# A change to a kernel

A Trainium2 kernel in raw Bass. Each change is traced through the code before it is run; then its result is given, and at the end why.

## The inputs

From the reference program:

~~~python
kernel_name = 'mk_xattn_ffn_d2_seqx_r8_27bf2f'
~~~

The reference program's inputs, by name, type and shape:

~~~text
x: float32 [4, 256, 128]
ctx_1024: float32 [4, 256, 128]
L0_xattn_Wq: float32 [128, 128]
L0_xattn_bq: float32 [128]
L0_xattn_Wk: float32 [128, 128]
L0_xattn_bk: float32 [128]
L0_xattn_Wv: float32 [128, 128]
L0_xattn_bv: float32 [128]
L0_xattn_Wo: float32 [128, 128]
L0_xattn_bo: float32 [128]
L0_ffn_gate_w1: float32 [128, 128]
L0_ffn_gate_b1: float32 [128]
L0_ffn_gate_w2: float32 [8, 128]
L0_ffn_gate_b2: float32 [8]
L0_ffn_W1: float32 [512, 128]
L0_ffn_b1: float32 [512]
L0_ffn_W2: float32 [128, 512]
L0_ffn_b2: float32 [128]
L0_ffn_TW1: float32 [8, 512, 128]
L0_ffn_Tb1: float32 [8, 512]
L0_ffn_TW2: float32 [8, 128, 512]
L0_ffn_Tb2: float32 [8, 128]
L1_xattn_wq_w: float32 [128, 1024]
L1_xattn_wq_b: float32 [1024]
L1_xattn_wk_w: float32 [128, 1024]
L1_xattn_wk_b: float32 [1024]
L1_xattn_wv_w: float32 [128, 1024]
L1_xattn_wv_b: float32 [1024]
L1_xattn_mk: float32 [1, 128, 1024]
L1_xattn_mv: float32 [1, 128, 1024]
L1_xattn_wo_w: float32 [1024, 128]
L1_xattn_wo_b: float32 [128]
L1_ffn_Wr: float32 [128, 8]
L1_ffn_router_bias: float32 [8]
L1_ffn_Wg: float32 [4, 128, 64]
L1_ffn_Wu: float32 [4, 128, 64]
L1_ffn_Wd: float32 [4, 64, 128]
L1_ffn_conv_w: float32 [4, 1, 128]
L1_ffn_conv_b: float32 [128]
~~~

## The kernel

This version passes the check below. Parts that the changes do not touch are left out, as marked.

~~~python
from contextlib import ExitStack
import numpy as np
import concourse.bass as bass
from concourse import mybir
F32 = mybir.dt.float32
BF16 = mybir.dt.bfloat16
ALU = mybir.AluOpType
ACT = mybir.ActivationFunctionType
AX = mybir.AxisListType
P = 128
B, S, D = 4, 256, 128
T = B * S
NT = T // P
TB = S // P
H = 16
DK0 = D // H
DK1 = 64
MEM = 128
KT1 = (S + MEM) // P
E, F = 8, 512
J = P // E
FC = F // P
EM, EI = 4, 64
KC = 4
EPS = 1e-5
QPART = (0, 1, 0, 1, 0, 2)
KPART = (0, 0, 1, 1, 2, 0)
ST0 = len(QPART) * DK0
ST0X = ST0 + 2
PACK = {}
def _pack(name, *widths):
    at = 0
    for key, w in widths:
        PACK[key] = (name, at, w)
        at += w
    return at
N_EARLY = _pack("early", ("wk0", D), ("wv0", D), ("wq0", D), ("ident", P), ("bk0", 1), ("bq0", 1),
                ("gb1", 1), ("gb2", 1), ("b1", FC), ("bq1", H // 2), ("bk1", H // 2), ("convw", KC))
N_LATE = _pack("late", ("wo0", 4 * D), ("den_pick", 4 * H), ("den_spread", 4 * P), ("gw1", D), ("gw2", P),
               ("delta", J), ("w1", F), ("w2", FC * D), ("tb1", F), ("tb2", D), ("wgu", 2 * EM * EI),
               ("wd", 2 * D), ("wr", E), ("before", E * E))
ROWS = {}
_at = 0
for _k, _w in (("bv0", D), ("bo0", D), ("b2", D), ("bo1", D), ("convb", D), ("rb", E), ("bv1", H * DK1)):
    ROWS[_k] = (_at, _w)
    _at += _w
N_ROWS = _at
def schedule():
    units = []
    ring = [0]
    def small(kind, key, readers, banks=(0, 1)):
        units.append((kind, key, (banks[ring[0] % len(banks)],), readers))
        ring[0] += 1
# ... lines 54 to 120 left out
    for h in range(H):
        for qt in range(TB):
            small("a1", (0, h, qt), "v", wide)
    small("t1", (0,), "v", wide)
# ... lines 125 to 161 left out
def xattn_ffn_kernel(nc, x, ctx_t, early, late, rows, tw1, tw2, wq1, wk1, wv1, wo1, mem_k, mem_v, out):
    units = schedule()
    index, count, reads = {}, {}, {}
    last_of_bank, before = {}, []
# ... lines 166 to 168 left out
        before.append([last_of_bank.get(k) for k in banks])
        for k in banks:
            last_of_bank[k] = (kind, count[kind], readers)
    with ExitStack() as ctx:
        def sb(name, shape, dt=F32):
            return ctx.enter_context(nc.sbuf_tensor(name, shape, dt))
        sems = {}
        def sem(name):
            if name not in sems:
                sems[name] = ctx.enter_context(nc.semaphore(name))
            return sems[name]
        psum = ctx.enter_context(nc.psum_tensor("psum", [P, 8, 512], F32))
        r_q = sb("r_q", [P, 2 * H * S])
        r_k = sb("r_k", [P, 2 * H * S])
        r_p = sb("r_p", [P, 4096])
        r_w = sb("r_w", [P, 6144])
        r_o = sb("r_o", [P, 4096])
        r_v = sb("r_v", [P, NT * H * DK1])
        tw_sb = [r_q[:, i * 4096:(i + 1) * 4096] for i in range(2)]
        qa = [r_q[:, i * H * S:(i + 1) * H * S].rearrange("p (h s) -> p h s", h=H) for i in range(2)]
        kb = [r_k[:, i * H * S:(i + 1) * H * S].rearrange("p (h s) -> p h s", h=H) for i in range(2)]
        half_k = H * S // 2
        stack = [r_k[:, i * half_k:(i + 1) * half_k].bitcast(BF16).rearrange("p (h s) -> p h s", h=H)
                 for i in range(4)]
        q_stack, k_stack = stack[:2], stack[2:]
        p0 = r_p[:, :].rearrange("p (n j k s) -> p n j k s", n=4, j=2, k=2)
        p1 = r_p[:, 0:4 * KT1 * S].rearrange("p (n k s) -> p n k s", n=4, k=KT1)
# ... lines 196 to 201 left out
        wq1_sb, wk1_sb, wv1_sb, wo1_sb = (r_w[:, i * 1024:(i + 1) * 1024] for i in range(4))
        mem_k_sb = r_w[:, 4096:4096 + H * MEM].rearrange("p (h m) -> p h m", h=H)
        u0 = [r_o[:, i * 1024:(i + 1) * 1024] for i in range(2)]
        un0 = r_o[:, 2048:3072]
        ct1 = [r_o[:, i * 2048:(i + 1) * 2048].rearrange("p (c s) -> p c s", c=H // 2) for i in range(2)]
        ff_u = [r_o[:, i * 1024:(i + 1) * 1024] for i in range(2)]
        ff_y = [r_o[:, (2 + i) * 1024:(3 + i) * 1024] for i in range(2)]
        mem_v_sb = r_p[:, 4 * KT1 * S:4 * KT1 * S + H * DK1]
        v0 = r_v[:, 0:NT * H * 32].rearrange("p (t h e) -> p t h e", t=NT, h=H)
        v1 = r_v[:, :].rearrange("p (t n) -> p t n", t=NT)
        hid = [r_p[:, i * 256:(i + 1) * 256] for i in range(2)]
        hidt = [r_p[:, 512 + i * 256:512 + (i + 1) * 256] for i in range(2)]
        gu_t = [r_p[:, 1024 + i * 256:1024 + (i + 1) * 256] for i in range(2)]
        gu_w = [r_p[:, 1536 + i * 256:1536 + (i + 1) * 256] for i in range(2)]
        conv = r_p[:, 2560:2560 + T]
        ctx_sb = sb("ctx_sb", [P, T])
        early_sb = sb("early_sb", [P, N_EARLY])
        late_sb = sb("late_sb", [P, N_LATE])
        rows_sb = sb("rows_sb", [P, N_ROWS])
        xs = [sb("x0_sb", [P, NT, D]), sb("x1_sb", [P, NT, D]), sb("x2_sb", [P, NT, D])]
        xs.append(xs[0])
        xb = xs
        xn = sb("xn", [P, NT, D])
        xt = sb("xt", [P, T])
        stats = sb("stats", [P, NT, 6])
        mv = sb("mv", [P, NT, 2])
        veps = sb("veps", [P, NT])
        rstd = sb("rstd", [P, NT])
        minus_half = sb("minus_half", [P, NT])
        neg_max = sb("neg_max", [P, 2, TB, H])
        nm_rest = sb("nm_rest", [P, TB, H])
        nm_part = sb("nm_part", [P, TB, 2 * H], BF16)
        ident_bf = sb("ident_bf", [P, P], BF16)
        nmt0 = sb("nmt0", [2 * H, S], BF16)
        nmt1 = sb("nmt1", [H, S])
        rden1 = sb("rden1", [P, 2, S])
        rden0 = rden1[0:H, 0, :]
        ones64 = sb("ones64", [P, DK1])
        hsum = sb("hsum", [P, B])
        gate_relu = [r_p[:, b * S:(b + 1) * S] for b in range(B)]
        gcol = sb("gcol", [P, B])
        gdiag = sb("gdiag", [P, B, J])
        gwide = sb("gwide", [P, B, P])
        mb1 = sb("mb1", [P, FC, B])
        router = r_o[:, 2 * NT * E * E:2 * NT * E * E + 4 * NT * E].rearrange("p (n t e) -> p n t e", n=4, t=NT)
        cmp_gt, cmp_eq = (r_o[:, i * NT * E * E:(i + 1) * NT * E * E].rearrange("p (t i j) -> p t i j", t=NT, i=E)
                          for i in range(2))
        rank = sb("rank", [P, NT, E])
        cw_sum = sb("cw_sum", [P, 2, NT])
        stay = sb("stay", [P, NT])
        def pk(key, p=P):
            name, at, w = PACK[key]
            return (early_sb if name == "early" else late_sb)[0:p, at:at + w]
        def row(key):
            at, w = ROWS[key]
            return rows_sb[:, at:at + w]
        ident = pk("ident")
        scratch = nc.dram_tensor("parts_dram", [2, 3, P, T], BF16).ap()
        def ready(eng, kind, *key):
            n, banks = index[kind, key]
            eng.wait_ge(sem(kind + "_filled"), n)
            return banks[0]
        def bank(n, cols=slice(0, 512), parts_=slice(0, P)):
            return psum[parts_, n, cols]
        x_tiles = x.rearrange("(t p) d -> p t d", p=P)
        out_tiles = out.rearrange("(t p) d -> p t d", p=P)
        block = ctx.enter_context(nc.Block())
        @block.sync
        def _(sp):
            sp.dma_start(xs[0][:, :, :], x_tiles).then_inc(sem("x_loaded"), 16)
            sp.dma_start(ctx_sb[:, :], ctx_t).then_inc(sem("ctx_loaded"), 16)
            sp.dma_start(early_sb[:, :], early).then_inc(sem("early_loaded"), 16)
            sp.dma_start(rows_sb[:, :], rows.broadcast_to([P, N_ROWS])).then_inc(sem("rows_loaded"), 16)
            sp.dma_start(late_sb[:, :], late).then_inc(sem("late_loaded"), 16)
            for i in (1, 0):
                for n in range(3):
                    sp.wait_ge(sem(f"part{n}_ready"), 2 - i)
                    sp.dma_start(scratch[i, n], part[i][n]).then_inc(sem("parts_stored"), 16)
            sp.wait_ge(sem("parts_stored"), 6 * 16)
            sp.wait_ge(sem("stack_ones"), 1)
            def load_stacks(b):
                if b >= 2:
                    sp.wait_ge(sem("s0_filled"), index["s0", (b - 2, H // 2 - 1)][0])
                for i, to, of in ((1, k_stack[b % 2], KPART), (0, q_stack[b % 2], QPART)):
                    for g, n in enumerate(of):
                        src = scratch[i, n].rearrange("(h d) t -> d h t", d=DK0)[:, :, b * S:(b + 1) * S]
                        sp.dma_start(to[g * DK0:(g + 1) * DK0], src).then_inc(sem(f"stack_loaded{b % 2}"), 16)
            load_stacks(0)
            load_stacks(1)
            sp.dma_start(tw_sb[0], tw1).then_inc(sem("tw_loaded"), 16)
            sp.dma_start(tw_sb[1], tw2).then_inc(sem("tw_loaded"), 16)
            for w, to in ((wq1, wq1_sb), (wk1, wk1_sb), (wv1, wv1_sb), (wo1, wo1_sb)):
                sp.dma_start(to, w).then_inc(sem("w1_loaded"), 16)
            sp.dma_start(mem_k_sb[0:DK1], mem_k).then_inc(sem("w1_loaded"), 16)
            for b in range(B):
                sp.wait_ge(sem("t0_read_v"), b + 1)
                for n in range(2):
                    sp.dma_start(q_stack[b % 2][ST0 + n:ST0 + n + 1],
                                 nmt0[n * H:(n + 1) * H, :]).then_inc(sem("max0_stored"), 16)
                if b + 2 < B:
                    load_stacks(b + 2)
            sp.wait_ge(sem("y1_filled"), B)
            sp.dma_start(mem_v_sb, mem_v).then_inc(sem("memv_loaded"), 16)
            for b in range(B):
                sp.wait_ge(sem("t1_read_v"), b + 1)
                sp.dma_start(qa[b % 2][DK1:DK1 + 1], nmt1[:, :]).then_inc(sem("max1_stored"), 16)
            for t in range(NT):
                sp.wait_ge(sem("f3_read_v"), t + 1)
                sp.dma_start(out_tiles[:, t, :], xs[1][:, t, :]).then_inc(sem("out_stored"), 16)
            sp.wait_ge(sem("out_stored"), 16 * NT)
        @block.tensor
        def _(pe):
            def matmul(o, w, m, start=True, stop=True):
                return nc.tensor.matmul(o, w, m, start=start, stop=stop, skip_group_check=True)
            def k0(o, half):
                if half == 0:
                    pe.wait_ge(sem("ctx_loaded"), 16)
                    pe.wait_ge(sem("early_loaded"), 16)
                return matmul(bank(o), pk("wk0"), ctx_sb[:, half * 512:(half + 1) * 512])
            def v0_(o, half):
                for t in range(4):
                    at = half * 512 + t * P
                    mm = matmul(bank(o, slice(t * P, (t + 1) * P)), ctx_sb[:, at:at + P], pk("wv0"))
                return mm
            def transposes(layer, o, half):
                for b in range(2):
                    pe.wait_ge(sem("xn_ready"), layer * B + half * 2 + b + 1)
                    for t in range(TB):
                        n = b * TB + t
                        mm = nc.tensor.transpose(bank(o, slice(n * P, (n + 1) * P)), xn[:, half * 4 + n, :], ident)
                return mm
            def q0(o, half):
                pe.wait_ge(sem("xt0_read_a"), half + 1)
                return matmul(bank(o), pk("wq0"), xt[:, half * 512:(half + 1) * 512])
            def a0(o, b, u):
                if u == 0:
                    pe.wait_ge(sem(f"stack_loaded{b % 2}"), 12 * 16 * (b // 2 + 1))
                hp, qt = u // 2, u % 2
                for j in range(2):
                    h = 2 * hp + j
                    mm = matmul(bank(o, slice(j * S, (j + 1) * S)),
                                q_stack[b % 2][0:ST0, h, qt * P:(qt + 1) * P], k_stack[b % 2][0:ST0, h, :])
                return mm
            def t0(o, b):
                pe.wait_ge(sem("nm_part_ready"), b + 1)
                pe.wait_ge(sem("ident_ready"), 1)
                for qt in range(TB):
                    mm = nc.tensor.transpose(bank(o, slice(0, P), slice(0, 2 * H)).bitcast(BF16)[:, qt * P:(qt + 1) * P],
                                             nm_part[:, qt, :], ident_bf[:, :])
                return mm
            def s0(o, b, hp):
                if hp == 0:
                    pe.wait_ge(sem("max0_stored"), 2 * 16 * (b + 1))
                for j in range(2):
                    h = 2 * hp + j
                    for kt in range(TB):
                        mm = matmul(bank(o + j, slice(kt * S, (kt + 1) * S)),
                                    k_stack[b % 2][0:ST0X, h, kt * P:(kt + 1) * P], q_stack[b % 2][0:ST0X, h, :])
                return mm
            def o0(o, b, g):
                if b == 0 and g == 0:
                    pe.wait_ge(sem("v0_read_v"), 2)
                pe.wait_ge(sem("s0_read_a"), 8 * b + 2 * g + 2)
                for kt in range(TB):
                    for j in range(4):
                        pair = 8 * b + 2 * g + j // 2
                        mm = matmul(bank(o, slice(0, S), slice(32 * j, 32 * j + 32)),
                                    v0[:, b * TB + kt, 4 * g + j, :], p0[:, pair % 4, j % 2, kt, :],
                                    start=(kt == 0), stop=(kt == TB - 1))
                return mm
            def d0(o, b):
                if b == 0:
                    pe.wait_ge(sem("late_loaded"), 16)
                pe.wait_ge(sem("o0_read_a"), 4 * b + 4)
                for g in range(4):
                    mm = matmul(bank(o, slice(0, S), slice(0, H)), pk("den_pick")[:, g * H:(g + 1) * H],
                                u0[b % 2][:, g * S:(g + 1) * S], start=(g == 0), stop=(g == 3))
                return mm
            def e0(o, b, half):
                pe.wait_ge(sem("d0_read_v"), b + 1)
                for j in range(2):
                    g = 2 * half + j
                    mm = matmul(bank(o, slice(j * S, (j + 1) * S)), pk("den_spread", H)[:, g * P:(g + 1) * P],
                                rden0)
                return mm
            def w0(o, b):
                pe.wait_ge(sem("e0_read_v"), 2 * b + 2)
                for t in range(TB):
                    for g in range(4):
                        mm = matmul(bank(o, slice(t * P, (t + 1) * P)),
                                    un0[:, g * S + t * P:g * S + (t + 1) * P], pk("wo0")[:, g * D:(g + 1) * D],
                                    start=(g == 0), stop=(g == 3))
                return mm
            def v1_(o, t, half):
                if t == 0 and half == 0:
                    pe.wait_ge(sem("w1_loaded"), 5 * 16)
                return matmul(bank(o), ctx_sb[:, t * P:(t + 1) * P], wv1_sb[:, half * 512:(half + 1) * 512])
            def k1(o, b, c):
                return matmul(bank(o, slice(0, S)), wk1_sb[:, c * P:(c + 1) * P], ctx_sb[:, b * S:(b + 1) * S])
            def g1(o, half):
                pe.wait_ge(sem("xt1_read_a"), half + 1)
                return matmul(bank(o), pk("gw1"), xt[:, half * 512:(half + 1) * 512])
            def gc(o):
                pe.wait_ge(sem("g1_read_a"), 2)
                return matmul(bank(o, slice(0, B)), pk("gw2"), hsum[:, :])
            def mb(o):
                pe.wait_ge(sem("gc_read_v"), 1)
                for c in range(FC):
                    mm = matmul(bank(o, slice(c * B, (c + 1) * B)), pk("tb1")[:, c * P:(c + 1) * P], gcol[:, :])
                return mm
            def merge(i, o, k):
                if i == 0 and k == 0:
                    pe.wait_ge(sem("tw_loaded"), 2 * 16)
                    pe.wait_ge(sem("gdiag_ready"), 1)
                for n in range(8):
                    at = (k * 8 + n) * P if i == 0 else (n * FC + k) * P
                    mm = matmul(bank(o, slice(n * B * J, (n + 1) * B * J)), tw_sb[i][:, at:at + P],
                                gdiag[:, :, :].rearrange("p b j -> p (b j)"))
                return mm
            def u1(o, b, c2):
                if b == 0 and c2 == 0:
                    pe.wait_ge(sem("m1_read_v"), 4)
                for j in range(2):
                    c = 2 * c2 + j
                    mm = matmul(bank(o, slice(j * S, (j + 1) * S)), mw1[:, b, c * P:(c + 1) * P],
                                xt[:, b * S:(b + 1) * S])
                return mm
            def y1(o, b):
                if b == 0:
                    pe.wait_ge(sem("m2_read_v"), 4)
                pe.wait_ge(sem("ffy_ready"), b + 1)
                for t in range(TB):
                    for c in range(FC):
                        matmul(bank(o, slice(t * P, (t + 1) * P)), ff_y[b % 2][:, c * S + t * P:c * S + (t + 1) * P],
                               mw2[:, c, b, :], start=(c == 0), stop=False)
                    mm = matmul(bank(o, slice(t * P, (t + 1) * P)), gwide[:, b, :], pk("tb2"), start=False)
                return mm
            def q1(o, b, c):
                if b == 0 and c == 0:
                    pe.wait_ge(sem("xt2_read_a"), 2)
                return matmul(bank(o, slice(0, S)), wq1_sb[:, c * P:(c + 1) * P], xt[:, b * S:(b + 1) * S])
            def tops(ap):
                return ap.bitcast(BF16)[:, 1::2]
            def a1(o, b, h, qt):
                qn, kn = index["q1", (b, h // 2)][0], index["k1", (b, h // 2)][0]
                for who in ("a" if h % 2 == 0 else "v"):
                    pe.wait_ge(sem("q1_read_" + who), qn)
                    pe.wait_ge(sem("k1_read_" + who), kn)
                w = tops(qa[b % 2][0:DK1, h, qt * P:(qt + 1) * P])
                matmul(bank(o, slice(0, S)), w, tops(kb[b % 2][0:DK1, h, :]))
                return matmul(bank(o, slice(S, S + MEM)), w, tops(mem_k_sb[0:DK1, h, :]))
            def t1(o, b):
                pe.wait_ge(sem("a1_read_v"), H * TB * (b + 1))
                for qt in range(TB):
                    mm = nc.tensor.transpose(bank(o, slice(qt * P, (qt + 1) * P), slice(0, H)),
                                             neg_max[:, b % 2, qt, :], ident)
                return mm
            def s1(o, b, h):
                if h == 0:
                    pe.wait_ge(sem("max1_stored"), 16 * (b + 1))
                    pe.wait_ge(sem("kb_ones"), 1)
                for kt in range(KT1):
                    w = kb[b % 2][0:DK1 + 1, h, kt * P:(kt + 1) * P] if kt < TB else mem_k_sb[0:DK1 + 1, h, :]
                    mm = matmul(bank(o + kt // 2, slice((kt % 2) * S, (kt % 2 + 1) * S)), w,
                                qa[b % 2][0:DK1 + 1, h, :])
                return mm
            def o1(o, b, hp):
                pe.wait_ge(sem("s1_read_a"), H * b + 2 * hp + 2)
                if b == 0 and hp == 0:
                    pe.wait_ge(sem("memv_loaded"), 16)
                    pe.wait_ge(sem("ones64_ready"), 1)
                for den in range(2):
                    for kt in range(KT1):
                        for j in range(2):
                            h = 2 * hp + j
                            if den:
                                w = ones64[:, :]
                            elif kt < TB:
                                w = v1[:, b * TB + kt, h * DK1:(h + 1) * DK1]
                            else:
                                w = mem_v_sb[:, h * DK1:(h + 1) * DK1]
                            mm = matmul(bank(o, slice(den * S, (den + 1) * S), slice(j * DK1, (j + 1) * DK1)), w,
                                        p1[:, (H * b + h) % 4, kt, :], start=(kt == 0), stop=(kt == KT1 - 1))
                return mm
            def w1(o, b):
                pe.wait_ge(sem("o1_read_v"), (H // 2) * (b + 1))
                for t in range(TB):
                    for c in range(H // 2):
                        mm = matmul(bank(o, slice(t * P, (t + 1) * P)), ct1[b % 2][:, c, t * P:(t + 1) * P],
                                    wo1_sb[:, c * D:(c + 1) * D], start=(c == 0), stop=(c == H // 2 - 1))
                return mm
            def rt(o):
                pe.wait_ge(sem("xt3_read_a"), 2)
                for t in range(NT):
                    mm = matmul(bank(o, slice(t * E, (t + 1) * E)), xt[:, t * P:(t + 1) * P], pk("wr"))
                return mm
            def gu(o, t):
                return matmul(bank(o), xt[:, t * P:(t + 1) * P], pk("wgu"))
            def ht(o, t):
                pe.wait_ge(sem("hid_ready"), t + 1)
                for c in range(2):
                    mm = nc.tensor.transpose(bank(o, slice(c * P, (c + 1) * P)), hid[t % 2][:, c * P:(c + 1) * P],
                                             ident)
                return mm
            def f3(o, t):
                pe.wait_ge(sem("ht_read_a"), t + 1)
                if t == 0:
                    pe.wait_ge(sem("conv_ready"), 1)
                for c in range(2):
                    matmul(bank(o, slice(0, D)), hidt[t % 2][:, c * P:(c + 1) * P], pk("wd")[:, c * D:(c + 1) * D],
                           start=(c == 0), stop=False)
                return matmul(bank(o, slice(0, D)), conv[:, t * P:(t + 1) * P], ident, start=False)
            emit = {
                "k0": k0, "v0": v0_, "q0": q0, "a0": a0, "t0": t0, "s0": s0, "o0": o0, "d0": d0, "e0": e0, "w0": w0,
                "v1": v1_, "k1": k1, "g1": g1, "gc": gc, "mb": mb, "u1": u1, "y1": y1, "q1": q1, "a1": a1, "t1": t1,
                "s1": s1, "o1": o1, "w1": w1, "rt": rt, "gu": gu, "ht": ht, "f3": f3,
                "m1": lambda o, k: merge(0, o, k), "m2": lambda o, k: merge(1, o, k),
                "xt0": lambda o, h: transposes(0, o, h), "xt1": lambda o, h: transposes(1, o, h),
                "xt2": lambda o, h: transposes(2, o, h), "xt3": lambda o, h: transposes(3, o, h),
            }
            for (kind, key, banks, _), earlier in zip(units, before):
                for was in earlier:
                    if was:
                        for who in was[2]:
                            pe.wait_ge(sem(f"{was[0]}_read_{who}"), was[1])
                emit[kind](banks[0], *key).then_inc(sem(kind + "_filled"), 1)
        @block.scalar
        def _(act):
            def done(ins, kind):
                return ins.then_inc(sem(kind + "_read_a"), 1)
            hsum_n = 0
            for kind, key, banks, readers in units:
                if "a" not in readers:
                    continue
                o = ready(act, kind, *key)
                if kind in ("k0", "q0"):
                    i, half = (1 if kind == "k0" else 0), key[0]
                    done(nc.scalar.activation(qk_f[i][:, half * 512:(half + 1) * 512], bank(o), ACT.Identity,
                                              bias=pk("bk0" if i else "bq0")), kind)
                elif kind in ("xt0", "xt1", "xt2", "xt3"):
                    layer, half = int(kind[2]), key[0]
# ... lines 543 to 557 left out
                                               scale=float(DK0) ** -0.5)
                    ins.then_inc(sem("s0_read_a"), 1)
                elif kind == "o0":
                    b, g = key
                    if b >= 2 and g == 0:
                        act.wait_ge(sem("e0_read_v"), 2 * (b - 2) + 2)
                        act.wait_ge(sem("d0_filled"), b - 1)
                    nc.scalar.activation(u0[b % 2][:, g * S:(g + 1) * S], bank(o, slice(0, S)),
                                         ACT.Copy).then_inc(sem("o0_read_a"), 1)
                elif kind == "g1":
                    act.wait_ge(sem("o0_filled"), 4 * B)
                    for j in range(2):
                        b = 2 * key[0] + j
                        ins = nc.scalar.activation(gate_relu[b], bank(o, slice(j * S, (j + 1) * S)), ACT.Relu,
                                                   bias=pk("gb1"), accum_out=hsum[:, b:b + 1])
                    done(ins, kind)
                elif kind in ("k1", "q1"):
                    b, c = key
                    if kind == "k1" and b == 0 and c == 0:
                        act.wait_ge(sem("s0_filled"), 8 * B)
                    if kind == "q1" and b == 0 and c == 0:
                        act.wait_ge(sem("m2_filled"), 4)
                    if b >= 2:
                        act.wait_ge(sem("s1_filled"), index["s1", (b - 2, 2 * c)][0])
                    to = (kb if kind == "k1" else qa)[b % 2]
                    done(nc.scalar.activation(to[0:DK1, 2 * c, :], bank(o, slice(0, S), slice(0, DK1)), ACT.Identity,
                                              bias=pk("bk1" if kind == "k1" else "bq1")[0:DK1, c:c + 1]), kind)
                elif kind == "u1":
                    b, c2 = key
                    if b == 0 and c2 == 0:
                        act.wait_ge(sem("mb_read_v"), 1)
                        act.wait_ge(sem("w0_filled"), B)
                    if b >= 2 and c2 == 0:
                        act.wait_ge(sem("ffy_ready"), b - 1)
                    for j in range(2):
                        c = 2 * c2 + j
                        ins = nc.scalar.activation(ff_u[b % 2][:, c * S:(c + 1) * S], bank(o, slice(j * S, (j + 1) * S)),
                                                   ACT.Identity, bias=mb1[:, c, b:b + 1])
                    ins.then_inc(sem("u1_read_a"), 1)
                    if c2 == 1:
                        act.wait_ge(sem("cubic_ready"), b + 1)
                        nc.scalar.activation(ff_y[b % 2], ff_y[b % 2], ACT.Tanh,
                                             scale=0.7978845608028654).then_inc(sem("tanh_ready"), 1)
                elif kind == "s1":
                    b, h = key
                    n = H * b + h
                    if n >= 4:
                        act.wait_ge(sem("o1_filled"), (n - 4) // 2 + 1)
                    elif n == 0:
                        act.wait_ge(sem("y1_filled"), B)
                    nc.scalar.activation(p1[:, n % 4].rearrange("p k s -> p (k s)"),
                                         psum[:, o:o + 2, :].rearrange("p a n -> p (a n)")[:, 0:KT1 * S], ACT.Exp,
                                         scale=float(DK1) ** -0.5).then_inc(sem("s1_read_a"), 1)
                elif kind == "rt":
                    nc.scalar.activation(router[:, 0].rearrange("p t e -> p (t e)"), bank(o, slice(0, NT * E)),
                                         ACT.Tanh, scale=0.5).then_inc(sem("rt_read_a"), 1)
                elif kind == "gu":
                    t = key[0]
                    if t == 0:
                        act.wait_ge(sem("o1_filled"), B * H // 2)
                    if t >= 2:
                        act.wait_ge(sem("gu_read_v"), t - 1)
                    nc.scalar.activation(gu_t[t % 2], bank(o, slice(0, 256)), ACT.Tanh,
                                         scale=0.5).then_inc(sem("gu_read_a"), 1)
                elif kind == "ht":
                    t = key[0]
                    if t >= 2:
                        act.wait_ge(sem("f3_filled"), t - 1)
                    nc.scalar.activation(hidt[t % 2], bank(o, slice(0, 256)), ACT.Copy).then_inc(sem("ht_read_a"), 1)
        @block.gpsimd
        def _(pool):
            steps = [0]
            def then(ins):
                steps[0] += 1
                ins.then_inc(sem("pool_step"), 1)
                pool.wait_ge(sem("pool_step"), steps[0])
            then(nc.gpsimd.memset(k_stack[0][0:64], 1.0))
            nc.gpsimd.memset(k_stack[1][0:64], 1.0).then_inc(sem("stack_ones"), 1)
            pool.wait_ge(sem("stack_ones"), 1)
            then(nc.gpsimd.memset(minus_half[:, :], -0.5))
            for i in range(2):
                then(nc.gpsimd.memset(kb[i][DK1:DK1 + 1], 1.0))
            def inverse_root(layer, b):
                if layer * B + b:
                    pool.wait_ge(sem("rstd_ready"), layer * B + b)
                t = slice(b * TB, (b + 1) * TB)
                pool.wait_ge(sem("mv_ready"), layer * B + b + 1)
                then(nc.gpsimd.tensor_scalar(veps[:, t], mv[:, t, 1], EPS, None, ALU.add))
                nc.gpsimd.tensor_tensor(rstd[:, t], veps[:, t], minus_half[:, t], ALU.pow).then_inc(sem("rstd_ready"), 1)
            for b in range(B):
                inverse_root(0, b)
            for i in (1, 0):
                n = 1 - i
                pool.wait_ge(sem("k0_read_a" if i else "q0_read_a"), 2)
                pool.wait_ge(sem("part0_ready"), n + 1)
                if n:
                    pool.wait_ge(sem("part2_ready"), n)
                nc.gpsimd.tensor_tensor(rest, qk_f[i], part[i][0], ALU.subtract).then_inc(sem("rest_ready"), 1)
                pool.wait_ge(sem("part1_ready"), n + 1)
                nc.gpsimd.tensor_tensor(part[i][2], rest, part[i][1], ALU.subtract).then_inc(sem("part2_ready"), 1)
            pool.wait_ge(sem("parts_stored"), 6 * 16)
            pool.wait_ge(sem("part2_ready"), 2)
            nc.gpsimd.memset(mem_k_sb[DK1:DK1 + 1], 1.0).then_inc(sem("kb_ones"), 1)
            pool.wait_ge(sem("kb_ones"), 1)
            pool.wait_ge(sem("rows_loaded"), 16)
            def add_bias(layer, b, key, value=None):
                for t in range(b * TB, (b + 1) * TB):
                    ins = nc.gpsimd.tensor_tensor(xb[layer][:, t, :], xs[layer][:, t, :], row(key), ALU.add)
                ins.then_inc(sem("bias_added"), 1)
            for b in range(B):
                pool.wait_ge(sem("xn_ready"), b + 1)
                add_bias(0, b, "bo0")
            for b in range(B):
                inverse_root(1, b)
                pool.wait_ge(sem("xn_ready"), B + b + 1)
                add_bias(1, b, "b2")
            def square(b):
                pool.wait_ge(sem("u1_read_a"), 2 * b + 2)
                if b >= 2:
                    pool.wait_ge(sem("y1_filled"), b - 1)
                nc.gpsimd.tensor_tensor(ff_y[b % 2], ff_u[b % 2], ff_u[b % 2], ALU.mult).then_inc(sem("square_ready"), 1)
            square(0)
            for b in range(B):
                if b + 1 < B:
                    square(b + 1)
                inverse_root(2, b)
                pool.wait_ge(sem("xn_ready"), 2 * B + b + 1)
                add_bias(2, b, "bo1")
            for b in range(B):
                inverse_root(3, b)
                pool.wait_ge(sem("xn_ready"), 3 * B + b + 1)
                add_bias(3, b, "convb")
        @block.vector
        def _(dve):
            steps = [0]
            def then(ins):
                steps[0] += 1
                ins.then_inc(sem("vector_step"), 1)
                dve.wait_ge(sem("vector_step"), steps[0])
            def signal(ins, kind):
                return ins.then_inc(sem(kind + "_read_v"), 1)
            def moments(layer, b):
                src = xs[layer]
                for t in range(b * TB, (b + 1) * TB):
                    ins = nc.vector.bn_stats(stats[:, t, :], src[:, t, :])
                then(ins)
                for t in range(b * TB, (b + 1) * TB):
                    ins = nc.vector.bn_aggr(mv[:, t, :], stats[:, t, :])
                ins.then_inc(sem("mv_ready"), 1)
            def normalise(layer, b):
                dve.wait_ge(sem("rstd_ready"), layer * B + b + 1)
                if layer:
                    dve.wait_ge(sem(f"xt{layer - 1}_filled"), 2)
                for t in range(b * TB, (b + 1) * TB):
                    ins = nc.vector.tensor_scalar(xn[:, t, :], xs[layer][:, t, :], mv[:, t, 0:1], rstd[:, t:t + 1],
                                                  ALU.subtract, ALU.mult)
                ins.then_inc(sem("xn_ready"), 1)
            def two_parts(i):
                n = 1 - i
                dve.wait_ge(sem("k0_read_a" if i else "q0_read_a"), 2)
                nc.vector.tensor_copy(part[i][0], qk_f[i]).then_inc(sem("part0_ready"), 1)
                dve.wait_ge(sem("rest_ready"), n + 1)
                nc.vector.tensor_copy(part[i][1], rest).then_inc(sem("part1_ready"), 1)
            nc.vector.memset(ones64[:, :], 1.0).then_inc(sem("ones64_ready"), 1)
            then(nc.vector.memset(v0[:, :, :, :].rearrange("p t h e -> p (t h e)"), 1.0))
            dve.wait_ge(sem("x_loaded"), 16)
            for b in range(B):
                moments(0, b)
            for b in range(B):
                normalise(0, b)
            dve.wait_ge(sem("early_loaded"), 16)
            nc.vector.tensor_copy(ident_bf[:, :], ident).then_inc(sem("ident_ready"), 1)
            two_parts(1)
            dve.wait_ge(sem("rows_loaded"), 16)
            def cubic(b):
                u, y = ff_u[b % 2], ff_y[b % 2]
                dve.wait_ge(sem("square_ready"), b + 1)
                then(nc.vector.tensor_scalar(y, y, 0.044715, 1.0, ALU.mult, ALU.add))
                nc.vector.tensor_tensor(y, y, u, ALU.mult).then_inc(sem("cubic_ready"), 1)
                dve.wait_ge(sem("tanh_ready"), b + 1)
                nc.vector.scalar_tensor_tensor(y, y, 1.0, u, ALU.add, ALU.mult).then_inc(sem("ffy_ready"), 1)
            def routing():
                s, biased, chosen, cw = (router[:, i] for i in range(4))
                dve.wait_ge(sem("rt_read_a"), 1)
                then(nc.vector.tensor_scalar(s, s, 0.5, 0.5, ALU.mult, ALU.add))
                then(nc.vector.tensor_tensor(biased, s, row("rb").unsqueeze(1).to_broadcast([P, NT, E]), ALU.add))
                other = biased.unsqueeze(2).to_broadcast([P, NT, E, E])
                mine = biased.unsqueeze(3).to_broadcast([P, NT, E, E])
                then(nc.vector.tensor_tensor(cmp_gt[:, :, :, :], other, mine, ALU.is_gt))
                then(nc.vector.tensor_tensor(cmp_eq[:, :, :, :], other, mine, ALU.is_equal))
                then(nc.vector.tensor_tensor(cmp_eq[:, :, :, :].rearrange("p t i j -> p t (i j)"),
                                             cmp_eq[:, :, :, :].rearrange("p t i j -> p t (i j)"),
                                             pk("before").unsqueeze(1).to_broadcast([P, NT, E * E]), ALU.mult))
# ... lines 751 to 761 left out
                then(nc.vector.tensor_tensor(stay[:, :], cw[:, :, EM], cw[:, :, EM + 2], ALU.add))
                dve.wait_ge(sem("bias_added"), 4 * B)
                for t in range(NT):
                    ins = nc.vector.scalar_tensor_tensor(xs[2][:, t, :], xn[:, t, :], stay[:, t:t + 1],
# ... lines 766 to 786 left out
            for kind, key, banks, readers in units:
# ... lines 788 to 833 left out
                elif kind in ("w0", "w1"):
                    b, layer = key[0], 0 if kind == "w0" else 2
                    dve.wait_ge(sem("bias_added"), layer * B + b + 1)
                    signal(nc.vector.tensor_tensor(
                        xs[layer + 1][:, b * TB:(b + 1) * TB, :].rearrange("p t d -> p (t d)"), bank(o, slice(0, S)),
                        xb[layer][:, b * TB:(b + 1) * TB, :].rearrange("p t d -> p (t d)"), ALU.add), kind)
                    dve.wait_ge(sem(kind + "_read_v"), b + 1)
                    moments(layer + 1, b)
# ... lines 842 to 848 left out
                elif kind in ("k1", "q1"):
                    b, c = key
                    if kind == "k1" and b == 0 and c == 0:
                        dve.wait_ge(sem("s0_filled"), 8 * B)
                    if kind == "q1" and b == 0 and c == 0:
                        dve.wait_ge(sem("m2_filled"), 4)
                    if b >= 2:
                        dve.wait_ge(sem("s1_filled"), index["s1", (b - 2, 2 * c + 1)][0])
                    to = (kb if kind == "k1" else qa)[b % 2]
                    signal(nc.vector.tensor_scalar(to[0:DK1, 2 * c + 1, :], bank(o, slice(0, S), slice(DK1, P)),
                                                   pk("bk1" if kind == "k1" else "bq1")[DK1:P, c:c + 1], None,
                                                   ALU.add), kind)
                elif kind == "gc":
# ... lines 862 to 894 left out
                elif kind == "y1":
                    b = key[0]
                    dve.wait_ge(sem("bias_added"), B + b + 1)
                    signal(nc.vector.scalar_tensor_tensor(
                        xs[2][:, b * TB:(b + 1) * TB, :].rearrange("p t d -> p (t d)"), bank(o, slice(0, S)), 0.5,
                        xb[1][:, b * TB:(b + 1) * TB, :].rearrange("p t d -> p (t d)"), ALU.mult, ALU.add), kind)
                    dve.wait_ge(sem("y1_read_v"), b + 1)
                    moments(2, b)
# ... lines 903 to 946 left out
def _layout(inp):
    g = {k: np.ascontiguousarray(np.asarray(v)) for k, v in inp.items()}
    def cols(v, n=P):
        return np.ascontiguousarray(v.reshape(-1, n).T)
# ... lines 951 to 974 left out
    pack["delta"] = np.tile(np.eye(J, dtype=np.float32), (E, 1))
# ... lines 976 to 984 left out
    pack["before"] = np.tile(np.tril(np.ones((E, E), np.float32), -1).reshape(1, -1), (P, 1))
# ... lines 986 to 991 left out
    return {
# ... lines 993 to 999 left out
        "wo1": g["L1_xattn_wo_w"].reshape(H // 2, P, D).transpose(1, 0, 2).reshape(P, -1),
        "mem_k": g["L1_xattn_mk"][0].reshape(MEM, H, DK1).transpose(2, 1, 0),
        "mem_v": g["L1_xattn_mv"][0],
    }
def kernel(**inputs):
# ... lines 1005 to 1008 left out
    for name, a in _layout(inputs).items():
        a = np.ascontiguousarray(a)
        arrays[f"in_{name}"] = a
        args.append(nc.dram_tensor(f"in_{name}", a.shape, F32, kind="ExternalInput").ap())
    args.append(nc.dram_tensor("out_x", (T, D), F32, kind="ExternalOutput").ap())
# ... lines 1014 to 1017 left out
~~~

## The check

Each version is built for the chip and then run in the instruction-level simulator with its race detector on. The run must end, and the outputs must be finite and agree with the reference within bounds. A version can fail by a data race, a semaphore race, a deadlock, NaN or inf, wrong values, a read of memory that it has not written, or a refusal by the build. The simulator fills memory that was never written with NaN and refuses most reads of bytes that still belong to an earlier tile. The race detector takes semaphore waits and drains, with what follows from them, as order. Queue order serves between TensorE's matmuls and transposes, except in the row-tile case below; on another engine it does not order a compute instruction's write after an earlier compute instruction's read, whatever the distance. It also counts as data races, when nothing orders them, two engines on one PSUM bank and 32-partition quadrant, reads included; two matmuls from different row tiles of one tiling mode into one bank and quadrant; and two Pool instructions in which different Q7 cores both read or both write the same 16 partitions, the cores being counted from each operand's start partition. A wait on an engine's compute instruction covers its earlier compute instructions. Most reads of SBUF or PSUM bytes last written under another tensor's name are refused, padding included.

## Change 1, to the kernel above

~~~diff
--- before.py
+++ after.py
@@ -278,7 +278,7 @@
                     sp.wait_ge(sem(f"part{n}_ready"), 2 - i)
                     sp.dma_start(scratch[i, n], part[i][n]).then_inc(sem("parts_stored"), 16)
             sp.wait_ge(sem("parts_stored"), 6 * 16)
-            sp.wait_ge(sem("stack_ones"), 1)
+            sp.wait_ge(sem("stack_ones"), 2)
             def load_stacks(b):
                 if b >= 2:
                     sp.wait_ge(sem("s0_filled"), index["s0", (b - 2, H // 2 - 1)][0])
@@ -356,7 +356,7 @@
                     h = 2 * hp + j
                     for kt in range(TB):
                         mm = matmul(bank(o + j, slice(kt * S, (kt + 1) * S)),
-                                    k_stack[b % 2][0:ST0X, h, kt * P:(kt + 1) * P], q_stack[b % 2][0:ST0X, h, :])
+                                    k_stack[b % 2][:, h, kt * P:(kt + 1) * P], q_stack[b % 2][:, h, :])
                 return mm
             def o0(o, b, g):
                 if b == 0 and g == 0:
@@ -459,11 +459,11 @@
             def s1(o, b, h):
                 if h == 0:
                     pe.wait_ge(sem("max1_stored"), 16 * (b + 1))
-                    pe.wait_ge(sem("kb_ones"), 1)
+                    pe.wait_ge(sem("kb_ones"), 2)
                 for kt in range(KT1):
-                    w = kb[b % 2][0:DK1 + 1, h, kt * P:(kt + 1) * P] if kt < TB else mem_k_sb[0:DK1 + 1, h, :]
+                    w = kb[b % 2][:, h, kt * P:(kt + 1) * P] if kt < TB else mem_k_sb[:, h, :]
                     mm = matmul(bank(o + kt // 2, slice((kt % 2) * S, (kt % 2 + 1) * S)), w,
-                                qa[b % 2][0:DK1 + 1, h, :])
+                                qa[b % 2][:, h, :])
                 return mm
             def o1(o, b, hp):
                 pe.wait_ge(sem("s1_read_a"), H * b + 2 * hp + 2)
@@ -631,12 +631,7 @@
                 steps[0] += 1
                 ins.then_inc(sem("pool_step"), 1)
                 pool.wait_ge(sem("pool_step"), steps[0])
-            then(nc.gpsimd.memset(k_stack[0][0:64], 1.0))
-            nc.gpsimd.memset(k_stack[1][0:64], 1.0).then_inc(sem("stack_ones"), 1)
-            pool.wait_ge(sem("stack_ones"), 1)
             then(nc.gpsimd.memset(minus_half[:, :], -0.5))
-            for i in range(2):
-                then(nc.gpsimd.memset(kb[i][DK1:DK1 + 1], 1.0))
             def inverse_root(layer, b):
                 if layer * B + b:
                     pool.wait_ge(sem("rstd_ready"), layer * B + b)
@@ -646,6 +641,12 @@
                 nc.gpsimd.tensor_tensor(rstd[:, t], veps[:, t], minus_half[:, t], ALU.pow).then_inc(sem("rstd_ready"), 1)
             for b in range(B):
                 inverse_root(0, b)
+            pool.wait_ge(sem("rstd_ready"), B)
+            then(nc.gpsimd.memset(r_k[DK1:P, :], 0.0))
+            for i in range(2):
+                then(nc.gpsimd.memset(q_stack[i][0:DK1], 0.0))
+                nc.gpsimd.memset(k_stack[i][0:DK1], 1.0).then_inc(sem("stack_ones"), 1)
+                pool.wait_ge(sem("stack_ones"), i + 1)
             for i in (1, 0):
                 n = 1 - i
                 pool.wait_ge(sem("k0_read_a" if i else "q0_read_a"), 2)
@@ -657,8 +658,8 @@
                 nc.gpsimd.tensor_tensor(part[i][2], rest, part[i][1], ALU.subtract).then_inc(sem("part2_ready"), 1)
             pool.wait_ge(sem("parts_stored"), 6 * 16)
             pool.wait_ge(sem("part2_ready"), 2)
-            nc.gpsimd.memset(mem_k_sb[DK1:DK1 + 1], 1.0).then_inc(sem("kb_ones"), 1)
-            pool.wait_ge(sem("kb_ones"), 1)
+            then(nc.gpsimd.memset(mem_k_sb[DK1:P], 0.0))
+            then(nc.gpsimd.memset(mem_k_sb[DK1:DK1 + 1], 1.0))
             pool.wait_ge(sem("rows_loaded"), 16)
             def add_bias(layer, b, key, value=None):
                 for t in range(b * TB, (b + 1) * TB):
@@ -671,6 +672,11 @@
                 inverse_root(1, b)
                 pool.wait_ge(sem("xn_ready"), B + b + 1)
                 add_bias(1, b, "b2")
+            pool.wait_ge(sem("s0_filled"), B * H // 2)
+            pool.wait_ge(sem("bias_added"), 2 * B)
+            for i in range(2):
+                nc.gpsimd.memset(kb[i][DK1:DK1 + 1], 1.0).then_inc(sem("kb_ones"), 1)
+                pool.wait_ge(sem("kb_ones"), i + 1)
             def square(b):
                 pool.wait_ge(sem("u1_read_a"), 2 * b + 2)
                 if b >= 2:
~~~

### Trace

1. Hunks in order.
 - sp: the wait on `stack_ones` goes from 1 to 2.
 - PE `s0`: both operands go from partitions 0:50 (`ST0X`) to all 128 of `k_stack` and `q_stack` (bf16 views of `r_k`).
 - PE `s1`: `kb_ones` goes from 1 to 2. `kb` (`r_k`), `mem_k_sb` (`r_w`) and `qa` (`r_q`) go from 0:65 to 0:128.
 - Pool start: the memsets of `k_stack[0]`, `k_stack[1]` and of row 64 of `kb[0]`, `kb[1]` are removed.
 - Pool, after `inverse_root(0, b)`: a wait `rstd_ready` >= 4, zero `r_k[64:128]`, then per i zero `q_stack[i][0:64]`, ones in `k_stack[i][0:64]`, `stack_ones` +1.
 - Pool, after `parts_stored`: zero `mem_k_sb[64:128]`, then ones in its row 64. Its `kb_ones` increment is gone.
 - Pool, before `square`: waits `s0_filled` >= 32 and `bias_added` >= 8, then ones in row 64 of `kb[0]`, `kb[1]`, each `kb_ones` +1.

2. Map of `r_k` (8192 fp32 columns). `half_k` = 16*256/2 = 2048. `q_stack[0]`, `q_stack[1]` are columns 0:2048 and 2048:4096; `k_stack[0]`, `k_stack[1]` are 4096:6144 and 6144:8192. `kb[0]` is 0:4096 (both q stacks) and `kb[1]` is 4096:8192 (both k stacks). `memset(r_k[DK1:P, :], 0.0)` covers rows 64..127 of every one of them. Zero bits are zero in bf16 and in fp32.

3. Does `s0` now sum anything extra? The contraction row by row: 0..47 are loaded by six 8-row DMAs per side; 48 and 49 are ones in k and the maxima in q (`q_stack[b % 2][ST0 + n:ST0 + n + 1]`); 50..63 are 1.0 in k and 0.0 in q; 64..127 are 0 in both. The extra products are all 0, so the sum is that of 50 rows. For b=2 and b=3 the stacks are reused: `load_stacks` rewrites 0..47 and the max DMAs rewrite 48 and 49; nothing printed touches 50..127. The values hold for all four b.

4. Order of these fills against `s0`. Pool runs zero r_k (`then`), zero q_stack[0] (`then`), ones k_stack[0] (+1, wait 1), zero q_stack[1] (`then`), ones k_stack[1] (+1, wait 2). sp waits for 2 before `load_stacks(0)`, so every fill precedes every stack DMA. PE waits `stack_loaded0` >= 192 in `a0` and then `max0_stored` >= 32 for b=0. The chain Pool -> sp -> DMA -> PE covers rows 50..127, which no DMA writes. Both increments of `stack_ones` come from Pool, with a wait between them.

5. Could moving the memsets later clobber a user of `r_k`, such as `qk_f`, `part`, `rest` or `mw1`, whose definitions are among the lines left out? The earlier version set row 64 of `kb[0]` and `kb[1]` once at the start and `s1` read it at the end, across all 8192 columns. A full-height tenant of `r_k` in between would have destroyed those ones. The printed accesses of `r_k` are only stacks and `kb`, so the suspicion closes.

6. Deadlock at the new place? `pool.wait_ge(sem("rstd_ready"), B)` needs 4 increments, all Pool's own from `inverse_root(0, 0..3)`, which need `mv_ready` 1..4 from DVE's `moments(0, b)`. DVE's own waits there are `x_loaded` and `vector_step`. The `minus_half` memset with `then` stays ahead of the `pow`. After the memsets Pool goes to `rest`; sp needs the parts first and `stack_ones` second, both from Pool in that order. No cycle.

7. Pool cores. `r_k[64:128]` starts at 64, so core 0 takes 64..79; `kb[i][64:65]` starts at 64 too, again core 0. Fills of 0:64 use cores 0..3 on their own rows. `mem_k_sb[64:128]` and `mem_k_sb[64:65]` agree likewise. Each fill is also followed by a semaphore wait, which the Trainium skill's GPSIMD Engine Reference asks for between Pool instructions that share data across cores. All are SBUF memsets starting at partition 0 or 64, with 1 or 64 partitions.

8. `mem_k_sb` is `r_w[:, 4096:6144]`. Could zeroing rows 65..127 hit a live part buffer? The placement of `part`, `rest` and `qk_f` is left out. By size, six parts of 512 fp32 columns, two `qk_f` of 1024 and one `rest` of 1024 make 6144, the width of `r_w`, so overlap is plausible. The waits are `parts_stored` >= 96 and `part2_ready` >= 2. `parts_stored` at 96 means sp saw `part0`, `part1` and `part2` ready twice, so the DVE copies from `qk_f` and `rest`, the Pool subtracts and the DMA reads are finished. That covers all 128 rows of the full-height views. The `mem_k` DMA writes rows 0..63 only, disjoint from the fill.

9. Row 64 of `kb`. It now has two lives: 0 for `s0`, 1.0 for `s1`. Is the switch after all `s0` reads? `s0` has 4*8 = 32 units and Pool waits `s0_filled` >= B*H//2 = 4*16//2 = 32; the last is (3, 7). The stack DMAs reach rows 0..49 only. The concurrent `k1` writers, `to[0:DK1, 2 * c, :]` on ACT and `to[0:DK1, 2 * c + 1, :]` on DVE, touch rows 0..63, and `a1` reads 0..63. The memset of row 64 overlaps none.

10. Can Pool reach that point? Before it stands `add_bias(1, 3)`, which waits `xn_ready` >= 8. That follows `moments(1, b)` after `w0`, which already needs every `s0` result. `bias_added` >= 8 is Pool's own: 4 increments for layer 0 and 4 for layer 1. Neither wait depends on `square` or on `s1`. PE's first `s1` needs `q1` and `xt2`, which lie behind `y1`, which needs `square` from Pool; Pool gets there without `s1`. No cycle.

11. `s1` rows. Rows 0..63 are data. Row 64: `kb` 1.0 and `qa` the maxima from the `nmt1` DMA. Rows 65..127: `kb` is 0 from the `r_k` fill and `mem_k_sb` is 0 from its own. What does `qa` hold there? 0 times NaN would be NaN. `tw_sb[i] = r_q[:, i * 4096:(i + 1) * 4096]` are the exact columns of `qa[i]`, and `sp.dma_start(tw_sb[i], ...)` fills all 128 partitions and all 4096 columns. `q1` writes only rows 0..63, and the row DMA only row 64. Rows 65..127 therefore keep the loaded `tw1` and `tw2` weights, finite inputs, and each product is 0. The name is `r_q` in both views.

12. Order of those reads: `merge(0, ., 0)` makes PE wait `tw_loaded` >= 32, both DMAs, long before `s1`. First trip b=0 reads `qa[0]` from `tw1`, b=1 reads `qa[1]` from `tw2`, b=2 and b=3 repeat. The `kb` zeros, `mem_k_sb` zeros and ones, and both row-64 fills all precede the second `kb_ones` increment on Pool, and PE waits for 2. The lost increment on `mem_k_sb` is thus covered, since a wait covers Pool's earlier instructions.

13. PE shape: contraction 128, outputs still 128 partitions by 256 columns of fp32, the same banks and start flags. All operands start at partition 0, so no second row tile of one mode appears. Memory use is unchanged.

14. Weighing: no race, cycle or wrong term was found. The riskiest new access is `qa[b % 2][:, h, :]` rows 65..127, which meet zeros but must be finite; `sp.dma_start(tw_sb[1], tw2)` and its twin for `tw1` close it. Next is the change of row 64 in `kb`, closed by `pool.wait_ge(sem("s0_filled"), B * H // 2)`. What remains is risk in the lines left out. The forecast is that the version passes.

Verdict before the run: it passes the check (chance of passing: 93 in 100).

### Result

The version passed the check.

## Why change 1 passed

A near version deadlocked:

~~~text
DeadlockException: Deadlock detected!
simulate(): machine quiescent with 6 timeline(s) still parked — deadlock:
  Core 0: PL waits for PE, PE waits for DVE, DVE waits for PL.
  Core 0: PL is stuck at I-3578 (EventSemaphore, just before kernel.py:674): s0_filled (Sem116) is 16 and must be >= 32. PE I-569 (Matmult, kernel.py:315) would add 1, but comes 16 instructions after I-550, where PE is stuck; 15 more instructions would add to it.
[cut]
~~~

From that version to this one:

~~~diff
--- before.py
+++ after.py
@@ -669,13 +669,13 @@
                 pool.wait_ge(sem("xn_ready"), b + 1)
                 add_bias(0, b, "bo0")
-            pool.wait_ge(sem("s0_filled"), B * H // 2)
-            pool.wait_ge(sem("bias_added"), B)
-            for i in range(2):
-                nc.gpsimd.memset(kb[i][DK1:DK1 + 1], 1.0).then_inc(sem("kb_ones"), 1)
-                pool.wait_ge(sem("kb_ones"), i + 1)
             for b in range(B):
                 inverse_root(1, b)
                 pool.wait_ge(sem("xn_ready"), B + b + 1)
                 add_bias(1, b, "b2")
+            pool.wait_ge(sem("s0_filled"), B * H // 2)
+            pool.wait_ge(sem("bias_added"), 2 * B)
+            for i in range(2):
+                nc.gpsimd.memset(kb[i][DK1:DK1 + 1], 1.0).then_inc(sem("kb_ones"), 1)
+                pool.wait_ge(sem("kb_ones"), i + 1)
             def square(b):
                 pool.wait_ge(sem("u1_read_a"), 2 * b + 2)
~~~

The easiest place to break was row 64 of `kb[0]` and `kb[1]`. Here it is 0 while `s0` contracts 128 rows and 1.0 for `s1`, so Pool must wait for all 4 * 8 = 32 `s0` units. In program order, `pool.wait_ge(sem("s0_filled"), B * H // 2)` stands after the loop of `inverse_root(1, b)`. Its last trip passes `xn_ready` >= 8, which needs `w0` of b=3 and so all 32 `s0` units. The wait therefore cannot hold anything up.

The near version put that wait before the loop. Its message shows Pool stuck with `s0_filled` at 16, two batches of 8, while PE waits for DVE and DVE for Pool. `inverse_root(1, 0)`, which raises `rstd_ready` to 5, had not been reached. Likely DVE stood at `dve.wait_ge(sem("rstd_ready"), layer * B + b + 1)` in `normalise` for layer 1, with PE at I-550 needing a DVE read before the `s0` units of b=2. The message names the engines, not these two waits, and the DVE lines and `schedule` are partly left out.

The deciding rule comes from code and message: an in-order engine must not wait for work that depends on its own later instructions.

On a chip. No chip run of this version is shown, and a pass in the simulator leaves that open.

The trace in hindsight. Step 10 decided it: Pool reaches the new wait only after `xn_ready` >= 8, behind the `w0` results. Step 9 gives the count of 32.

Step 6 is false in "sp needs the parts first and `stack_ones` second, both from Pool in that order". Pool raises `stack_ones` to 2 before its first `rest` subtract, and `part0_ready` and `part1_ready` come from DVE; only `part2_ready` is Pool's. There is still no cycle, because those Pool fills wait only on `rstd_ready` and on Pool's own steps.

Steps 5, 8 and 11 leaned on left-out placements in `r_k`, `r_w` and `r_q`. The pass settles in the simulator that no unseen tenant spoils those rows in this version.

To carry over. When a fill moves behind a wait for another engine's full count, check whether that count needs anything the waiting engine issues later, such as the next layer's `inverse_root`. When a contraction is widened over padding, check that one operand is zero and the other finite in every added row at that time.
